# A change to a kernel

A Trainium2 kernel in Tile. Each change is traced through the code before it is run; then its result is given, and at the end why.

## The inputs

From the reference program:

~~~python
kernel_name = 'mk_flamingo_gated_d1_seqx_r4_f1fa02'
~~~

The reference program's inputs, by name, type and shape:

~~~text
x: float32 [4, 512, 512]
ctx_2048: float32 [4, 512, 512]
g_xattn: float32 [1]
g_ffn: float32 [1]
L0_xattn_ln_w: float32 [512]
L0_xattn_ln_b: float32 [512]
L0_xattn_wq: float32 [2048, 512]
L0_xattn_wq_scale: float32 []
L0_xattn_q_in_scale: float32 [512]
L0_xattn_wqx: float32 [2048, 512]
L0_xattn_wqx_scale: float32 []
L0_xattn_qx_in_scale: float32 [512]
L0_xattn_wk: float32 [1024, 512]
L0_xattn_wk_scale: float32 []
L0_xattn_k_in_scale: float32 [512]
L0_xattn_wv: float32 [1024, 512]
L0_xattn_wv_scale: float32 []
L0_xattn_v_in_scale: float32 [512]
L0_xattn_w_kv_x: float32 [2048, 512]
L0_xattn_qln_w: float32 [128]
L0_xattn_qln_b: float32 [128]
L0_xattn_kln_w: float32 [128]
L0_xattn_kln_b: float32 [128]
L0_xattn_qxln_w: float32 [128]
L0_xattn_qxln_b: float32 [128]
L0_xattn_kxln_w: float32 [128]
L0_xattn_kxln_b: float32 [128]
L0_xattn_wproj: float32 [512, 4096]
L0_xattn_proj_w_scale: float32 []
L0_xattn_proj_in_scale: float32 []
L0_xattn_proj_smooth: float32 [4096]
L0_ffn_w_gate_up: float32 [4096, 512]
L0_ffn_w_down: float32 [512, 2048]
~~~

## The kernel

This version passes the check below. Parts that the changes do not touch are left out, as marked.

~~~python
from contextlib import ExitStack
from functools import partial
import concourse.bass as bass
import concourse.tile as tile
from concourse import mybir
from concourse.masks import make_identity
from concourse._compat import with_exitstack
F32 = mybir.dt.float32
F16 = mybir.dt.float16
BF16 = mybir.dt.bfloat16
U16 = mybir.dt.uint16
AF = mybir.ActivationFunctionType
ALU = mybir.AluOpType
AX = mybir.AxisListType
PSUM = bass.MemoryType.PSUM
DRAM = bass.MemoryType.DRAM
B, S, H = 4, 512, 512
G, HPG, D = 8, 2, 128
NIC = H // 128
NT = S // 128
NCH = 2 * G * HPG
F = 2048
EPS = 1e-5
MAGIC = 1.5 * 2.0**23
ROUND7 = 1.5 * 2.0**30
FP8_TOP = 448.0 / 256.0
NUDGE = 1.0 + 2.0**-14
KVX_SCALE = 2.0**8
SHIFT_UP = 1.0 + 2.0**-10
LN_P_SCALE = 14 * 0.6931471805599453
PLAN = {
# ... lines 32 to 64 left out
class Ordered:
    on = [False]
    def __init__(self, tc, engine):
        self.tc, self.engine = tc, engine
    def __getattr__(self, name):
        f = getattr(self.engine, name)
        def call(*args, **kw):
            ins = f(*args, **kw)
            if self.on[0]:
                self.tc.keep_in_program_order(ins)
            return ins
        return call
# ... lines 77 to 94 left out
):
    nc = tc.nc
    cfg = PLAN
    v, sc, pe = [Ordered(tc, e) for e in (nc.vector, nc.scalar, nc.tensor)]
    gp, sy = nc.gpsimd, nc.sync
    const = ctx.enter_context(tc.tile_pool(name="const", bufs=1))
    dram = ctx.enter_context(tc.tile_pool(name="dram", bufs=1, space=DRAM))
    cat_d = [dram.tile([S, NCH, 128], F16, name=f"cat_d{b}") for b in range(B)]
    rsm_d = dram.tile([NCH, 128], F32, name="rsm_d")
    qx_d = [dram.tile([128, NIC, S], F16, name=f"qx_d{b}") for b in range(B)]
    ident = const.tile([128, 128], F32, name="ident")
    make_identity(nc, ident)
    ones = const.tile([128, 128], F32, name="ones")
    v.memset(ones, 1.0)
    ident16 = const.tile([128, 128], F16, name="ident16")
    v.tensor_copy(ident16, ident)
    ones16 = const.tile([128, 128], F16, name="ones16")
    v.memset(ones16, 1.0)
    lnp = const.tile([128, 1], F32, name="lnp")
    v.memset(lnp, LN_P_SCALE)
    mhalf = const.tile([128, 2, 3], F32, name="mhalf")
    v.memset(mhalf, -0.5)
    mhalf4 = const.tile([128, NT], F32, name="mhalf4")
    v.memset(mhalf4, -0.5)
    warm = const.tile([128, 1], F32, name="warm")
    sc.activation(warm, mhalf4[:, 0:1], AF.Exp)
    pp_p = ctx.enter_context(tc.tile_pool(name="pp_p", bufs=1, space=PSUM))
    keep = ctx.enter_context(ExitStack())
    xap = keep.enter_context(tc.tile_pool(name="xap", bufs=4))
    ptp = keep.enter_context(tc.tile_pool(name="ptp", bufs=3))
    attn = ctx.enter_context(ExitStack())
    pp_o = keep.enter_context(tc.tile_pool(name="pp_o", bufs=1, space=PSUM))
    zp = attn.enter_context(tc.tile_pool(name="zp", bufs=2))
    wfp = attn.enter_context(tc.tile_pool(name="wfp", bufs=4))
    def load_x(b):
        zs = []
        for tt in range(NT):
            xt = zp.tile([128, H], F32, name="xt", tag="xt", bufs=4)
            sy.dma_start(out=xt, in_=x[b * S + tt * 128 : b * S + tt * 128 + 128])
            zs.append(xt)
        return zs
    icol = const.tile([128, 4, NIC], F32, name="icol")
    sc.dma_start(out=icol, in_=in_cols)
    x_tiles = {0: load_x(0)}
    scl = const.tile([128, 8], F32, name="scl")
    sc.dma_start(out=scl[:, 0:6], in_=scales.broadcast_to((128, 6)))
    lnwb = const.tile([128, 2, NIC], F32, name="lnwb")
    sc.dma_start(out=lnwb, in_=ln_wb)
    def load_w(ty, g, ic, queue):
        wf = wfp.tile([128, 512], F32, name="wf")
        queue.dma_start(out=wf, in_=wall[ty, g, :, ic])
        return wf
    wf0 = [load_w(0, 0, ic, sc) for ic in range(NIC)]
    wb = const.tile([128, 2, 2, 384], F32, name="wb")
    sy.dma_start(out=wb, in_=qk_wb.broadcast_to((128, 2, 2, 384)))
    gt = const.tile([128, 2], F32, name="gt")
    sy.dma_start(out=gt, in_=gates.broadcast_to((128, 2)))
    smo = const.tile([128, NCH], F32, name="smo")
    sy.dma_start(out=smo, in_=smooth)
    tg = const.tile([128, 2], F32, name="tg")
    wmax = const.tile([128, 4], F32, name="wmax")
    rwmax = const.tile([128, 4], F32, name="rwmax")
    rs = const.tile([128, 4, NIC], F32, name="rs")
    lnq = const.tile([128, 2, 4, NIC], F32, name="lnq")
    sw = const.tile([128, 2, NIC, 3], F32, name="sw")
    swv = const.tile([128, 2, NIC], F32, name="swv")
    cs = const.tile([128, 4], F32, name="cs")
    rcs = const.tile([128, 4], F32, name="rcs")
    epsv = const.tile([128, 2, 2, 3], F32, name="epsv")
    rsm = const.tile([128, NCH], F32, name="rsm")
    psc = const.tile([128, 1], F32, name="psc")
# ... lines 166 to 168 left out
    def consts_first():
        m4 = const.tile([128, 4], F32, name="m4")
        v.tensor_reduce(m4, icol, AX.X, ALU.max)
        mt = pp_o.tile([128, S], F32, name="mt", tag="po", bufs=1)
        pe.transpose(mt[0:4, 0:128], m4, ident)
        v.reciprocal(rs, icol)
        yield
        mx = const.tile([4, 1], F32, name="mx4")
        v.tensor_reduce(mx, mt[0:4, 0:128], AX.X, ALU.max)
        v.tensor_scalar(rs, rs, 2.0**-8, None, ALU.mult)
        dg = const.tile([4, 4], F32, name="dg")
        v.tensor_scalar(dg, ident[0:4, 0:4], mx, None, ALU.mult)
        pe.matmul(mt[:, 128:132], ones[0:4, :], dg, start=True, stop=True)
        yield
        v.tensor_copy(wmax, mt[:, 128:132])
        yield
        v.reciprocal(rwmax, wmax)
        yield
        for dst, t in (
            (sw[:, 0, :, 0], 0),
            (sw[:, 0, :, 1], 0),
            (sw[:, 0, :, 2], 1),
            (swv[:, 0], 2),
        ):
            v.tensor_scalar(dst, icol[:, t], rwmax[:, t : t + 1], None, ALU.mult)
    def consts_ln():
        for i in range(2):
            v.tensor_tensor(
                lnq[:, i], rs, lnwb[:, i : i + 1].broadcast_to((128, 4, NIC)), ALU.mult
            )
    def consts_rest(load_rsr):
        for dst, t in ((sw[:, 1, :, 0], 3), (sw[:, 1, :, 1], 3)):
            v.tensor_scalar(dst, icol[:, t], rwmax[:, t : t + 1], None, ALU.mult)
        v.tensor_tensor(cs, wmax, scl[:, 0:4], ALU.mult)
        v.reciprocal(rsm, smo)
        v.tensor_scalar(cs, cs, 256.0, None, ALU.mult)
        v.tensor_tensor(psc, scl[:, 4:5], scl[:, 5:6], ALU.mult)
        v.reciprocal(rcs, cs)
        v.tensor_scalar(
            rsm[:, 0:16], rsm[:, 0:16], cs[:, 2:3], 2.0**-8, ALU.mult, ALU.mult
        )
        v.tensor_tensor(rcs, rcs, rcs, ALU.mult)
        v.tensor_scalar(
            rsm[:, 16:32], rsm[:, 16:32], 2.0**-8 / KVX_SCALE, None, ALU.mult
        )
        rt = pp_o.tile([128, S], F32, name="rt", tag="po", bufs=1)
        pe.transpose(rt[0:NCH, 0:128], rsm, ident)
        rr = const.tile([NCH, 128], F32, name="rr")
        v.tensor_copy(rr, rt[0:NCH, 0:128])
        sy.dma_start(out=rsm_d, in_=rr)
        for i in range(2):
            load_rsr(i)
        for ty, s, t in ((0, 0, 0), (0, 1, 0), (0, 2, 1), (1, 0, 3), (1, 1, 3)):
            for i in range(2):
                v.tensor_scalar(epsv[:, ty, i, s : s + 1], rcs[:, t : t + 1], EPS, None, ALU.mult)
    def consts_gates():
        sc.activation(tg, gt, AF.Tanh)
        v.tensor_scalar(psc, psc, tg[:, 0:1], 256.0, ALU.mult, ALU.mult)
    wsum = const.tile([128, 48], F32, name="wsum")
    with attn as ph:
        wqp = ph.enter_context(tc.tile_pool(name="wqp", bufs=4))
        qkp = ph.enter_context(tc.tile_pool(name="qkp", bufs=3))
        n_blocks = [0]
        vp = ph.enter_context(tc.tile_pool(name="vp", bufs=1))
        v_tiles = [vp.tile([128, NT, 260], F16, name=f"vv{i}") for i in range(4)]
        for t in v_tiles:
            gp.memset(t[:, :, 256:258], 1.0)
        ep = ph.enter_context(tc.tile_pool(name="ep", bufs=4))
        cp = ph.enter_context(tc.tile_pool(name="cp", bufs=2))
        sm = ph.enter_context(tc.tile_pool(name="sm", bufs=4))
        pp_s = ph.enter_context(tc.tile_pool(name="pp_s", bufs=2, space=PSUM))
# ... lines 240 to 242 left out
        def load_rsr(i):
            rsr[i] = cp.tile([128, 8, 128], F32, name="rsr", bufs=2)
            sy.dma_start(
                out=rsr[i].rearrange("p c d -> p (c d)"),
                in_=rsm_d[8 * i : 8 * i + 8].rearrange("c (o d) -> o (c d)", o=1).broadcast_to((128, 1024)),
            )
        def prep_self(b):
            t_ = xa[0, b] = xap.tile([128, NIC, 3, S], F16, name="xa")
            zs = x_tiles.pop(b, None) or load_x(b)
            yield
            mv = sm.tile([128, NT, 2], F32, name="mv1")
            for tt in range(NT):
                st = sm.tile([128, 6], F32, name="st1")
# ... lines 256 to 262 left out
            t2 = sm.tile([128, 5, NT], F32, name="t21")
# ... lines 264 to 288 left out
            def turn_x(ic):
                if b == 0 and ic > 1:
                    ps = pp_s.tile([128, 2, S], F32, name="ps_s")[:, 0]
                else:
                    ps = pp_o.tile(
# ... lines 294 to 302 left out
            def scale(ic, ts=range(4)):
                if ts[0]:
                    yb = ybs[ic]
                elif b == 0 and ic == 2:
                    yb = ep.tile([128, 4, S], BF16, name="yb", tag="e", bufs=2)
                else:
                    yb = zp.tile([128, 4, S], BF16, name="yb", tag="yb", bufs=2)
# ... lines 310 to 316 left out
            def clip(ic):
                v.tensor_scalar(ybs[ic], ybs[ic], -FP8_TOP, FP8_TOP, ALU.max, ALU.min)
            def nudge(ic):
                yh = yhs[ic] = ybs[ic].bitcast(F16)
                v.tensor_scalar(yh, ybs[ic], NUDGE, None, ALU.mult)
            def fp8(ic):
                yh = yhs[ic]
                yx = zp.tile([128, S], F16, name="yx", tag="yx", bufs=2)
                v.tensor_scalar(
                    t_[:, ic].bitcast(U16), yh[:, 0:3].bitcast(U16), ROUND7, ROUND7, ALU.add, ALU.subtract
                )
                v.tensor_scalar(
                    yx.bitcast(U16), yh[:, 3].bitcast(U16), ROUND7, ROUND7, ALU.add, ALU.subtract
                )
                sy.dma_start(out=qx_d[b][:, ic], in_=yx)
# ... lines 332 to 337 left out
            if b:
                todo = [(f, ic) for f, ic in todo if ic >= 0 and f is not none]
            if b == 0:
                todo = todo[:4] + [(scale, 0), (scale, 1), (scale, 2)] + [
# ... lines 342 to 347 left out
        def prep_cross():
            def load(b):
                t_ = xa[1, b] = xap.tile([128, NIC, 3, S], F16, name="xa")
                sy.dma_start(out=t_[:, :, 0], in_=qx_d[b])
                cf = []
                for ic in range(NIC):
                    c = zp.tile([128, S], F32, name="cf", tag="xt", bufs=4)
                    sy.dma_start(out=c, in_=ctxT[b, ic * 128 : ic * 128 + 128])
                    cf.append(c)
                return t_, cf
            for b in range(B):
                t_, cf = load(b)
                yield
                for ic in range(NIC):
                    sc.copy(t_[:, ic, 1], cf[ic])
                    (gp if cfg["cl"][ic] == "p" else v).tensor_tensor(t_[:, ic, 2], cf[ic], t_[:, ic, 1], ALU.subtract)
                    yield
        def prep_w(ty, g, wf, mul="v", low="v"):
            wq = wts[ty, g] = wqp.tile([128, NIC, 2, 512], F16, name="wq")
            ms = sm.tile([128, NIC, 3], F32, name="ms", bufs=2)
            def mean(ic):
                if mul == "s":
                    for s in range(3):
                        jk = zp.tile([128, 128], F32, name="jk", tag="jk", bufs=2)
                        sc.activation(
                            jk, wf[ic][:, s * 128 : s * 128 + 128], AF.Copy, accum_out=ms[:, ic, s : s + 1]
                        )
                    return
                v.tensor_reduce(
                    ms[:, ic],
                    wf[ic][:, 0:384].rearrange("p (s d) -> p s d", d=128),
                    AX.X,
                    ALU.add,
                    negate=True,
                )
            def shift(ic):
                v.scalar_tensor_tensor(
                    ms[:, ic], ms[:, ic], (-1.0 if mul == "s" else 1.0) / 128, sw[:, ty, ic], ALU.mult, ALU.mult
                )
            def scale(ic):
                w = wf[ic][:, 384:512]
                sc.activation(w, w, AF.Copy, scale=swv[:, ty, ic : ic + 1])
                for s in range(3):
                    w = wf[ic][:, s * 128 : s * 128 + 128]
                    a, m = sw[:, ty, ic, s : s + 1], ms[:, ic, s : s + 1]
                    if mul == "s":
                        sc.activation(w, w, AF.Identity, scale=a, bias=m)
                    else:
                        v.tensor_scalar(w, w, a, m, ALU.mult, ALU.add)
            def split(ic):
                sc.copy(wq[:, ic, 0], wf[ic])
                (gp if low == "p" else v).tensor_tensor(
                    wq[:, ic, 1], wf[ic], wq[:, ic, 0], ALU.subtract
                )
            steps = [(f, ic) for ic in range(NIC) for f in (mean, shift, scale, split)]
            if mul == "s":
                steps = [(f, ic) for f in (mean, shift) for ic in range(NIC)]
                steps += [(f, ic) for ic in range(NIC) for f in (scale, split)]
            for f, ic in steps:
                f(ic)
                yield
        class Block:
            def __init__(self, ty, g, b):
                self.ty, self.g, self.b = ty, g, b
                self.qk = qkp.tile([128, NT, 6, 128], F16, name="qk")
                self.v = v_tiles[n_blocks[0] % 4]
                n_blocks[0] += 1
            def proj_mm(self, pr, groups):
                xt, wq = xa[self.ty, self.b], wts[self.ty, self.g]
                if self.ty == 0:
                    parts = [(0, 256, 0), (256, 384, 1), (384, 512, 2)]
                    parts = [(a, z, ((t, 0), (t, 1))) for a, z, t in parts]
                else:
                    parts = [(0, 256, ((0, 0), (0, 1))), (256, 512, ((1, 0), (1, 1), (2, 0)))]
                for tiles in groups:
                    for a, z, terms in parts:
                        for ic in range(NIC):
                            for i in tiles:
                                tk = slice((pr * 2 + i) * 128, (pr * 2 + i + 1) * 128)
                                for t, h in terms:
                                    pe.matmul(
                                        self.ps[:, i, a:z],
                                        xt[:, ic, t, tk],
                                        wq[:, ic, h, a:z],
                                        start=(ic == 0 and (t, h) == terms[0]),
                                        stop=(ic == NIC - 1 and (t, h) == terms[-1]),
                                    )
            def proj_sq(self, i):
                for s in range(3):
                    jk = zp.tile([128, 128], F32, name="jk", tag="jk", bufs=2)
                    sc.activation(
                        jk,
                        self.ps[:, i, s * 128 : s * 128 + 128],
                        AF.Square,
                        accum_out=self.ss[:, 0, i, s : s + 1],
                    )
            def proj_var(self):
                ss = self.ss
                v.scalar_tensor_tensor(
                    ss[:, 1], ss[:, 0], 1.0 / 128, epsv[:, self.ty], ALU.mult, ALU.add
                )
                gp.tensor_tensor(ss[:, 2], ss[:, 1], mhalf, ALU.pow)
            def proj_vh(self, pr):
                sc.copy(self.v[:, pr * 2 : pr * 2 + 2, 128:256], self.ps[:, :, 384:512])
            def proj_out(self, pr):
                ty, ps = self.ty, self.ps
                z = zp.tile([128, 2, 384], F32, name="z", tag="z", bufs=3)
                v.tensor_tensor(
                    z, ps[:, :, 0:384], wb[:, 0, ty : ty + 1].broadcast_to((128, 2, 384)), ALU.mult
                )
                vt = self.v[:, pr * 2 : pr * 2 + 2]
                v.tensor_tensor(vt[:, :, 0:128], ps[:, :, 384:512], vt[:, :, 128:256], ALU.subtract)
                return z
            def proj_norm(self, z):
                ty, ss = self.ty, self.ss
                for i in range(2):
                    for s in range(3):
                        yield
                        zz = z[:, i, s * 128 : s * 128 + 128]
                        v.scalar_tensor_tensor(
                            zz,
                            zz,
                            ss[:, 2, i, s : s + 1],
                            wb[:, 1, ty, s * 128 : s * 128 + 128],
                            ALU.mult,
                            ALU.add,
                        )
            def proj_split(self, z, low=None):
                hl = self.hl = zp.tile([128, 2, 2, 384], F16, name="hl", tag="hl", bufs=2)
                sc.copy(hl[:, :, 0], z)
                (low or gp).tensor_tensor(hl[:, :, 1], z, hl[:, :, 0], ALU.subtract)
            def proj_turn(self, pr):
                hl = self.hl
                sy.dma_start_transpose(
                    self.qk[:, pr * 2 : pr * 2 + 2].rearrange("p t c q -> p (t c) q"),
                    hl.rearrange("p i a b -> p (i a b)"),
                )
        class Unit:
            def __init__(self, blk, j):
                self.blk, self.j = blk, j
                self.pt = ptp.tile([128, 2, 2, NT, 256], F16, name="pt")
                self.ob = cp.tile([128, NT, 128], BF16, name="ob")
                self.ps, self.dg, self.po, self.e = {}, {}, {}, {}
            def scores(self, h):
                qk, j = self.blk.qk, self.j
                ps = self.ps[h] = pp_s.tile([128, NT, 256], F32, name="ps_s")
                for t in range(NT):
                    for n, (kc, qc) in enumerate(((2, j), (2, j + 3), (5, j))):
                        pe.matmul(
                            ps[:, t],
                            qk[:, t, kc],
                            qk[:, 2 * h : 2 * h + 2, qc],
                            start=(t % 2 == 0 and n == 0),
                            stop=False,
                            skip_group_check=True,
                        )
            def top(self, h):
                self.mx = sm.tile([128, 256], F32, name="mx", bufs=2)
                v.tensor_reduce(self.mx, self.ps[h].rearrange("p t q -> p q t"), AX.X, ALU.max)
            def top_turn(self):
                self.mt = pp_o.tile([128, 2, 128], F32, name="mt", tag="rb", bufs=1)
                for i in range(2):
                    pe.transpose(self.mt[:, i], self.mx[:, i * 128 : i * 128 + 128], ident)
            def shift(self, h):
                nm = sm.tile([128, 2, 2], F32, name="nm", bufs=4)
                v.tensor_reduce(nm[:, 0], self.mt, AX.X, ALU.max, negate=True)
                v.scalar_tensor_tensor(nm[:, 1], nm[:, 0], SHIFT_UP, nm[:, 0], ALU.mult, ALU.min)
                dg = self.dg[h] = sm.tile([128, 2, 128], F16, name="dg", bufs=2)
                for i in range(2):
                    v.tensor_scalar(dg[:, i], ident16, nm[:, 1, i : i + 1], None, ALU.mult)
            def shift_mm(self, h):
                ps, dg = self.ps[h], self.dg.pop(h)
                for i in range(2):
                    pe.matmul(
                        ps[:, 2 * i : 2 * i + 2],
                        ones16,
                        dg.rearrange("p (o i) q -> p o (i q)", o=1).broadcast_to((128, 2, 256)),
                        start=False,
                        stop=True,
                        skip_group_check=True,
                    )
            def exps(self, h):
                e = self.e[h] = ep.tile([128, NT, 256], F32, name="e", bufs=2)
                sc.activation(e, self.ps.pop(h), AF.Exp, bias=lnp)
                sc.copy(self.pt[:, h, 0], e)
            def low(self, h, engine):
                e = self.e.pop(h)
                for i in range(2):
                    t = slice(2 * i, 2 * i + 2)
                    engine.tensor_tensor(self.pt[:, h, 1, t], e[:, t], self.pt[:, h, 0, t], ALU.subtract)
            def pv(self, h):
                vv, pt = self.blk.v, self.pt
                po = self.po[h] = pp_o.tile([128, 2, 132], F32, name="po", tag="po", bufs=1)
                for i in range(2):
                    q = slice(i * 128, i * 128 + 128)
                    for t in range(NT):
                        for n, (pl, a, z) in enumerate(((0, 128, 257), (0, 0, 128), (1, 128, 257))):
                            pe.matmul(
                                po[:, i, 0 : z - a],
                                pt[:, h, pl, t, q],
                                vv[:, t, a:z],
                                start=(t == 0 and n == 0),
                                stop=(t == NT - 1 and n == 2),
                                skip_group_check=True,
                            )
            def evac(self, h):
                blk, po = self.blk, self.po.pop(h)
                c = blk.ty * 16 + blk.g * 2 + self.j
                r = sm.tile([128, 2], F32, name="r", bufs=4)
                v.reciprocal(r, po[:, :, 128])
                yield
                for i in range(2):
                    v.scalar_tensor_tensor(
                        self.ob[:, 2 * h + i], po[:, i, 0:128], r[:, i : i + 1], rsr[c // 8][:, c % 8], ALU.mult, ALU.mult
                    )
                    yield
            def quant(self):
                ob = self.ob
                v.tensor_scalar(ob, ob, -FP8_TOP, FP8_TOP, ALU.max, ALU.min)
                yield
                oh = self.oh = cp.tile([128, NT, 128], F16, name="oh")
                v.tensor_scalar(oh, ob, NUDGE, None, ALU.mult)
                yield
                v.tensor_scalar(
                    oh.bitcast(U16), oh.bitcast(U16), ROUND7, ROUND7, ALU.add, ALU.subtract
                )
                yield
            def store(self):
                blk = self.blk
                c = blk.ty * 16 + blk.g * 2 + self.j
                sc.dma_start(
                    out=cat_d[blk.b][:, c].rearrange("(t p) d -> p t d", p=128),
                    in_=self.oh,
                )
        def weights(groups):
            todo = [(ty, g, ic) for ty, g in groups for ic in range(NIC)]
            got = []
            def load():
                if todo:
                    got.append(load_w(*todo.pop(0), sc))
            load()
            yield
            load()
            yield
            for ty, g in groups:
                n = 0
                for _ in prep_w(ty, g, got, "v", cfg["l3"][g] if ty == 0 else "v"):
                    n += 1
                    if n % 4 == 0:
                        load()
                    if n % 4 in (3, 0):
                        yield
                del got[:NIC]
        def abs_sums():
            wt = None
            for i in range(49):
                if wt is not None:
                    sc.activation(wt, wt, AF.Abs, accum_out=wsum[:, i - 1 : i])
                if i < 48:
                    src = (wgu if i < 32 else wdn).rearrange("p a b -> p (a b)")
                    wt = zp.tile([128, 512], F32, name="wt", tag="xt", bufs=4)
                    sc.dma_start(out=wt, in_=src[:, i % 32 * 512 : i % 32 * 512 + 512])
                yield
        def run(gen):
            if gen is not None:
                for _ in gen:
                    pass
        order = [(0, int(cfg["ord"][i]), int(cfg["ord"][i + 1])) for i in range(0, len(cfg["ord"]), 2)]
        order += [(ty, g, b) for ty in range(2) for g in range(G - 2 * ty) for b in range(B) if (ty, g, b) not in order]
        order += [(1, g, b) for b in range(B) for g in range(G - 2, G)]
        blocks = {}
        def pair_block(k):
            m = k // 2
            if m not in blocks:
                blocks[m] = Block(*order[m])
            return blocks[m]
        n_steps = 2 * len(order)
        groups = [(ty, g) for ty in range(2) for g in range(G)]
        n_self = 2 * G * B
        def go(gen, n=1):
            for _ in range(n):
                next(gen, None)
        plan = {}
        def put(gen, point, n=1):
            plan.setdefault(point, []).append((gen, n))
        LEAD = 3
        def background(point):
            for gen, n in plan.pop(point, ()):
                go(gen, n)
        units = {}
        prev, turn = [], []
        def together(a, b):
            a, b = iter(a), iter(b)
            live = True
            while live:
                live = next(a, 0) is None
                live = (next(b, 0) is None) or live
        def proj(k, groups=((0,), (1,))):
            blk = pair_block(k)
            if 0 in groups[0]:
                if k == 1:
                    blk.ps = pp_s.tile([128, 2, 512], F32, name="ps_s")
                else:
                    blk.ps = pp_p.tile([128, 2, 512], F32, name="ps_p", tag="pp")
                blk.ss = sm.tile([128, 3, 2, 3], F32, name="ss")
            blk.proj_mm(k % 2, groups)
            return blk, k % 2
        halves = []
        def step(s, k):
            u = units[s] = Unit(blocks[s // 2], s % 2) if s >= 0 else None
            p = prev.pop() if prev else None
            norm = iter(())
            if turn:
                turn.pop()()
            for h in range(2):
                n = 2 * s + h
                before = units[(n - 1) // 2] if n >= 1 else None
                two = units[(n - 2) // 2] if n >= 2 else None
                if before:
                    before.exps((n - 1) % 2)
                    before.low((n - 1) % 2, v if s >= n_steps - cfg["vl"] else gp)
                if h == 0:
                    if p:
                        p[0].proj_sq(1)
                        p[0].proj_vh(p[1])
                elif 0 <= k < n_steps:
                    pair_block(k).proj_sq(0)
                background(5 * s + 2 * h + LEAD)
                if u:
                    u.scores(h)
                if h == 0 and p:
                    z = p[0].proj_out(p[1])
                    p[0].proj_var()
                    norm = p[0].proj_norm(z)
                if u:
                    u.top(h)
                if two:
                    two.pv(n % 2)
                if u:
                    u.top_turn()
                if h == 0:
                    background(5 * s + 1 + LEAD)
                go(norm, 3)
                if u:
                    u.shift(h)
                if 0 <= k < n_steps:
                    proj(k, ((h,),))
                if u:
                    u.shift_mm(h)
                if h:
                    background(5 * s + 3 + LEAD)
                together(norm if h else iter([]), two.evac(n % 2) if two else ())
                if h and two:
                    run(two.quant())
                    two.store()
                    units.pop((n - 2) // 2)
            if p:
                p[0].proj_split(z)
                turn.append(partial(p[0].proj_turn, p[1]))
            if 0 <= k < n_steps:
                prev.append((pair_block(k), k % 2))
            background(5 * s + 4 + LEAD)
        Ordered.on[0] = True
        a, w, c = prep_self(0), prep_w(0, 0, wf0, "v", "p"), consts_first()
        go(a, 2)
        go(c)
        go(a)
        go(c)
        go(a)
        go(c)
        go(a)
        go(c, 2)
        go(a, 2)
        consts_ln()
        go(w)
        go(a)
        go(w)
        go(a)
        go(w)
        go(a)
        go(w, 2)
        go(a)
        go(w)
        go(a, 2)
        go(w)
        go(a, 4)
        go(w)
        go(a)
        run(w)
        go(a, 2)
        w1, w2 = [
            prep_w(0, g, [load_w(0, g, ic, sy) for ic in range(NIC)], cfg[f"m{g}"], cfg[f"l{g}"])
            for g in (1, 2)
        ]
        a1, a2, a3 = [prep_self(b) for b in range(1, B)]
        sc.activation(wb[:, :, :, 0:256], wb[:, :, :, 0:256], AF.Copy, scale=D**-0.5)
        blk, ps, ss, z = pair_block(0), {}, {}, {}
        def part(name, i=None):
            if name == "P":
                if i == 2:
                    prev.append(proj(2))
                    prev[0][0].proj_sq(0)
                else:
                    proj(i, ((0, 1),) if i == 0 else ((0,), (1,)))
                    ps[i], ss[i] = blk.ps, blk.ss
                return
            if name == "R":
                return consts_rest(load_rsr)
            blk.ps, blk.ss = ps[i], ss[i]
            if name == "Q":
                blk.proj_sq(0)
                blk.proj_sq(1)
            elif name == "H":
                blk.proj_vh(i)
            elif name == "V":
                blk.proj_var()
            elif name == "O":
                z[i] = blk.proj_out(i)
            elif name == "N":
                run(blk.proj_norm(z[i]))
            elif name == "S":
                blk.proj_split(z[i], v)
                blk.proj_turn(i)
        streams = dict(a=a, w1=w1, a1=a1, w2=w2, a2=a2, a3=a3)
        for k_, gen in streams.items():
            for point in cfg[k_]:
                put(gen, point)
        background(-100)
        for i, act in enumerate(cfg["anch"]):
            part(act[0], int(act[1]) if act[1:] else None)
            background(i - 99)
        blk.ps = blk.ss = None
        w, c = weights(groups[3:]), prep_cross()
        for point in cfg["w3"]:
            put(w, point)
        for s in range(20, n_steps):
            put(w, 5 * s + 3)
        for s in range(n_steps - 46, n_steps - 22, 4):
            put(w, 5 * s + 1)
        for b in range(B):
# ... lines 788 to 791 left out
        w = abs_sums()
        for s in range(n_self + 4, n_steps):
            put(w, 5 * s + 3)
        consts_gates()
        wp = [None] * 3
        cats, early = {}, {}
        def load_cat(i):
            if i in (0, 1):
                pool, tag = wqp, "wq"
            else:
                pool, tag = (ptp, "pt") if (i - 2) % 4 else (xap, "xa")
            cats[i] = pool.tile([128, NCH, 128], F16, name="cat", tag=tag)
            sy.dma_start_transpose(
                cats[i], cat_d[i // NT][i % NT * 128 : i % NT * 128 + 128].rearrange("t c d -> t (c d)")
            )
        def proj2_mm(ps, t, chunks=range(NCH)):
            for c in chunks:
                pe.matmul(
                    ps, cats[t][:, c], wp[c // 12][:, c % 12], start=(c == 0), stop=(c == NCH - 1)
                )
        for point in range(-5, LEAD):
            background(point)
        for s in range(n_steps):
            Ordered.on[0] = cfg["p0"] <= s < n_steps - 3
            if s in (36, 68):
                load_rsr(s // 32 + 1)
            if s == 3:
                step(-1, 6)
            step(s, s + 3 if s < 3 else s + 4)
            to_go = n_steps - s
            if to_go in (16, 12, 8):
                i = 4 - to_go // 4
                wp[i] = xap.tile([128, 12, H], F16, name="wp", tag="xa")
# ... lines 825 to 830 left out
            if to_go == 4:
                load_cat(2)
                ps = pp_p.tile([128, 2, 512], F32, name="ps_p", tag="pp")
                early.update({0: ps[:, 0], 1: ps[:, 1]})
            if to_go == 3:
                early[2] = pp_o.tile([128, 512], F32, name="ps_t", tag="rb", bufs=1)
            for i, chunks in cfg["early"].get(str(to_go), ()):
                proj2_mm(early[i], i, range(*chunks))
        for point in sorted(plan):
            background(point)
        last = units[n_steps - 1]
        last.exps(1)
        last.low(1, v)
        for h in range(2):
            last.pv(h)
            run(last.evac(h))
        run(last.quant())
        last.store()
        for to_go in (0, -1):
            for i, chunks in cfg["early"].get(str(to_go), ()):
                proj2_mm(early[i], i, range(*chunks))
        Ordered.on[0] = False
    with ExitStack() as ph:
        ffp = ph.enter_context(tc.tile_pool(name="ffp", bufs=1, side="right"))
        x1p = ph.enter_context(tc.tile_pool(name="x1p", bufs=2, side="right"))
        sm = ph.enter_context(tc.tile_pool(name="sm2", bufs=4, side="right"))
        stg = ph.enter_context(ExitStack())
        wtp = stg.enter_context(tc.tile_pool(name="wtp", bufs=cfg["wb"], side="right"))
        pj = ph.enter_context(tc.tile_pool(name="pj", bufs=2, space=PSUM, side="right"))
        pa = ph.enter_context(tc.tile_pool(name="pa", bufs=2, space=PSUM, side="right"))
        gu = ffp.tile([128, NIC, 2 * F], BF16, name="gu")
        dn = ffp.tile([128, F // 128, H], BF16, name="dn")
        ws_ = const.tile([128, 2], F32, name="ws_")
        th = const.tile([128, 2], F32, name="th")
        def scales_of_weights():
            tot = sm.tile([128, 2], F32, name="tot")
            v.tensor_reduce(tot[:, 0:1], wsum[:, 0:32], AX.X, ALU.add)
            v.tensor_reduce(tot[:, 1:2], wsum[:, 32:48], AX.X, ALU.add)
            pt_ = pj.tile([128, 2], F32, name="ptot", tag="pj")
            pe.matmul(pt_, ones, tot, start=True, stop=True)
            v.tensor_scalar(ws_[:, 0:1], pt_[:, 0:1], 1.0 / (2 * F * H), EPS, ALU.mult, ALU.max)
            v.tensor_scalar(ws_[:, 1:2], pt_[:, 1:2], 1.0 / (F * H), EPS, ALU.mult, ALU.max)
            v.reciprocal(th, ws_)
        loads = []
        def load_wt():
            i = len(loads)
            if i < 24:
                k = int(i >= 16)
                o = (i - 16 * k) * 1024
                src = (wdn if k else wgu).rearrange("p a b -> p (a b)")[:, o : o + 1024]
                wt = wtp.tile([128, 1024], F32, name="wt2")
                sy.dma_start(out=wt, in_=src)
                loads.append(wt)
        def ternary(i):
            k = int(i >= 16)
# ... lines 886 to 891 left out
            if i % cfg["tn"] == 0:
                v.tensor_scalar(dst, wt, MAGIC, None, ALU.subtract)
            else:
                sc.activation(dst, wt, AF.Copy, bias=-MAGIC)
            yield
        x1s, nts, scs = {}, {}, {}
        def proj2(t):
            xt = x1p.tile([128, H], F32, name="xt2", bufs=3)
            sy.dma_start(out=xt, in_=x[t * 128 : t * 128 + 128])
            if t in early:
                ps = early[t]
            else:
                ps = pj.tile([128, H], F32, name="psj", tag="pj")
                proj2_mm(ps, t)
            x1 = x1p.tile([128, H], F32, name="x1", bufs=B * NT)
            v.scalar_tensor_tensor(x1, ps, psc, xt, ALU.mult, ALU.add)
            st = sm.tile([128, 6], F32, name="st2")
            v.bn_stats(st, x1)
            mv = sm.tile([128, 2], F32, name="mv2")
            v.bn_aggr(mv, st)
            t2 = sm.tile([128, 4], F32, name="t22")
# ... lines 913 to 916 left out
            z = x1p.tile([128, H], F32, name="z2", bufs=2)
# ... lines 918 to 923 left out
            s2 = sm.tile([128, 2], F32, name="s2", bufs=B * NT)
# ... lines 925 to 927 left out
            n = x1p.tile([128, H], BF16, name="n")
            v.tensor_scalar(n, z, MAGIC, None, ALU.subtract)
            nt = x1p.tile([128, NIC, 128], BF16, name="nt", bufs=B * NT)
# ... lines 931 to 941 left out
        tiles, terns = [], []
# ... lines 943 to 964 left out
        pu = ph.enter_context(tc.tile_pool(name="pu", bufs=2, space=PSUM))
        hp = ph.enter_context(tc.tile_pool(name="hp", bufs=2))
        def gate_up(t):
            h = hp.tile([128, F], F32, name="h")
            s2 = scs[t]
            mx = sm.tile([128, 8], F32, name="mx")
            for fc in range(4):
                ga = pa.tile([128, 512], F32, name="ga")
                ub = pu.tile([128, 512], F32, name="ub")
# ... lines 974 to 982 left out
                sl = hp.tile([128, 512], F32, name="sl")
# ... lines 984 to 993 left out
            hq = hp.tile([128, F], BF16, name="hq")
            sc.activation(h, h, AF.Copy, scale=mx[:, 6:7], bias=MAGIC)
            v.tensor_scalar(hq, h, MAGIC, None, ALU.subtract)
            ht = hp.tile([128, F // 128, 128], BF16, name="ht", bufs=4)
            sy.dma_start_transpose(ht, hq)
            return ht
        def down(t, ht):
            ps = pj.tile([128, H], F32, name="psd", tag="pj")
            for c in range(F // 128):
                pe.matmul(ps, ht[:, c], dn[:, c], start=(c == 0), stop=(c == F // 128 - 1))
            o = hp.tile([128, H], F32, name="o")
            v.scalar_tensor_tensor(o, ps, scs[t][:, 1:2], x1s[t], ALU.mult, ALU.add)
            sy.dma_start(out=out[t * 128 : t * 128 + 128], in_=o)
# ... lines 1007 to 1018 left out
_OUTS = [((B * S, H), "float32")]
# ... lines 1020 to 1022 left out
    def rows(w):
        n, o, i = w.shape
        return w.transpose(0, 2, 1).reshape(n, i // 128, 128, o).transpose(0, 2, 1, 3)
# ... lines 1026 to 1054 left out
def kernel(**inputs):
# ... lines 1056 to 1062 left out
    for i, a in enumerate(_layout(inputs)):
        a = _np.ascontiguousarray(a)
        arrays[f"in_{i}_dram"] = a
        args.append(nc.dram_tensor(f"in_{i}_dram", a.shape, _mybir.dt.from_np(a.dtype), kind="ExternalInput").ap())
    for i, (shape, dtype) in enumerate(_OUTS):
        dt = _mybir.dt.from_np(_np.dtype(dtype))
        args.append(nc.dram_tensor(f"out_{i}_dram", shape, dt, kind="ExternalOutput").ap())
# ... lines 1070 to 1075 left out
~~~

## The check

Each version is built for the chip and then run in the instruction-level simulator with its race detector on. The run must end, and the outputs must be finite and agree with the reference within bounds. A version can fail by a data race, a semaphore race, a deadlock, NaN or inf, wrong values, a read of memory that it has not written, or a refusal by the build. The simulator fills memory that was never written with NaN and refuses most reads of bytes that still belong to an earlier tile. Tile gives a tile its slot at its first write; tiles of one tag take their slots in the order in which the code first writes them, while other ready work may be reordered; a deadlock over slots is found when the kernel is built.

## Change 1, to the kernel above

~~~diff
--- before.py
+++ after.py
@@ -412,54 +412,62 @@
                 self.qk = qkp.tile([128, NT, 6, 128], F16, name="qk")
                 self.v = v_tiles[n_blocks[0] % 4]
                 n_blocks[0] += 1
-            def proj_mm(self, pr, groups):
+        class Pair:
+            def __init__(self, k):
+                blk = pair_block(k)
+                self.ty, self.g, self.b, self.qk, self.v = blk.ty, blk.g, blk.b, blk.qk, blk.v
+                self.pr = k % 2
+                if k == 1:
+                    ps = pp_s.tile([128, 2, 512], F32, name="ps_s")
+                    self.ps = [ps[:, 0], ps[:, 1]]
+                else:
+                    self.ps = [pp_p.tile([128, 512], F32, name="ps_p", tag=f"pp{i}") for i in range(2)]
+                self.ss = sm.tile([128, 3, 2, 3], F32, name="ss")
+            def mm(self, tiles):
                 xt, wq = xa[self.ty, self.b], wts[self.ty, self.g]
                 if self.ty == 0:
                     parts = [(0, 256, 0), (256, 384, 1), (384, 512, 2)]
                     parts = [(a, z, ((t, 0), (t, 1))) for a, z, t in parts]
                 else:
                     parts = [(0, 256, ((0, 0), (0, 1))), (256, 512, ((1, 0), (1, 1), (2, 0)))]
-                for tiles in groups:
-                    for a, z, terms in parts:
-                        for ic in range(NIC):
-                            for i in tiles:
-                                tk = slice((pr * 2 + i) * 128, (pr * 2 + i + 1) * 128)
-                                for t, h in terms:
-                                    pe.matmul(
-                                        self.ps[:, i, a:z],
-                                        xt[:, ic, t, tk],
-                                        wq[:, ic, h, a:z],
-                                        start=(ic == 0 and (t, h) == terms[0]),
-                                        stop=(ic == NIC - 1 and (t, h) == terms[-1]),
-                                    )
-            def proj_sq(self, i):
+                for a, z, terms in parts:
+                    for ic in range(NIC):
+                        for i in tiles:
+                            tk = slice((self.pr * 2 + i) * 128, (self.pr * 2 + i + 1) * 128)
+                            for t, h in terms:
+                                pe.matmul(
+                                    self.ps[i][:, a:z],
+                                    xt[:, ic, t, tk],
+                                    wq[:, ic, h, a:z],
+                                    start=(ic == 0 and (t, h) == terms[0]),
+                                    stop=(ic == NIC - 1 and (t, h) == terms[-1]),
+                                )
+            def sq(self, i):
                 for s in range(3):
                     jk = zp.tile([128, 128], F32, name="jk", tag="jk", bufs=2)
                     sc.activation(
                         jk,
-                        self.ps[:, i, s * 128 : s * 128 + 128],
+                        self.ps[i][:, s * 128 : s * 128 + 128],
                         AF.Square,
                         accum_out=self.ss[:, 0, i, s : s + 1],
                     )
-            def proj_var(self):
+            def var(self):
                 ss = self.ss
                 v.scalar_tensor_tensor(
                     ss[:, 1], ss[:, 0], 1.0 / 128, epsv[:, self.ty], ALU.mult, ALU.add
                 )
                 gp.tensor_tensor(ss[:, 2], ss[:, 1], mhalf, ALU.pow)
-            def proj_vh(self, pr):
-                sc.copy(self.v[:, pr * 2 : pr * 2 + 2, 128:256], self.ps[:, :, 384:512])
-            def proj_out(self, pr):
-                ty, ps = self.ty, self.ps
-                z = zp.tile([128, 2, 384], F32, name="z", tag="z", bufs=3)
-                v.tensor_tensor(
-                    z, ps[:, :, 0:384], wb[:, 0, ty : ty + 1].broadcast_to((128, 2, 384)), ALU.mult
-                )
-                vt = self.v[:, pr * 2 : pr * 2 + 2]
-                v.tensor_tensor(vt[:, :, 0:128], ps[:, :, 384:512], vt[:, :, 128:256], ALU.subtract)
-                return z
-            def proj_norm(self, z):
-                ty, ss = self.ty, self.ss
+            def vh(self, i):
+                sc.copy(self.v[:, self.pr * 2 + i, 128:256], self.ps[i][:, 384:512])
+            def out(self, i):
+                ty, ps = self.ty, self.ps[i]
+                if i == 0:
+                    self.z = zp.tile([128, 2, 384], F32, name="z", tag="z", bufs=3)
+                v.tensor_tensor(self.z[:, i], ps[:, 0:384], wb[:, 0, ty], ALU.mult)
+                vt = self.v[:, self.pr * 2 + i]
+                v.tensor_tensor(vt[:, 0:128], ps[:, 384:512], vt[:, 128:256], ALU.subtract)
+            def norm(self):
+                ty, z, ss = self.ty, self.z, self.ss
                 for i in range(2):
                     for s in range(3):
                         yield
@@ -472,14 +480,13 @@
                             ALU.mult,
                             ALU.add,
                         )
-            def proj_split(self, z, low=None):
-                hl = self.hl = zp.tile([128, 2, 2, 384], F16, name="hl", tag="hl", bufs=2)
+            def split(self, low=None):
+                hl = zp.tile([128, 2, 2, 384], F16, name="hl", tag="hl", bufs=2)
+                z = self.z
                 sc.copy(hl[:, :, 0], z)
                 (low or gp).tensor_tensor(hl[:, :, 1], z, hl[:, :, 0], ALU.subtract)
-            def proj_turn(self, pr):
-                hl = self.hl
                 sy.dma_start_transpose(
-                    self.qk[:, pr * 2 : pr * 2 + 2].rearrange("p t c q -> p (t c) q"),
+                    self.qk[:, self.pr * 2 : self.pr * 2 + 2].rearrange("p t c q -> p (t c) q"),
                     hl.rearrange("p i a b -> p (i a b)"),
                 )
         class Unit:
@@ -630,7 +637,7 @@
         plan = {}
         def put(gen, point, n=1):
             plan.setdefault(point, []).append((gen, n))
-        LEAD = 3
+        LEAD = 9
         def background(point):
             for gen, n in plan.pop(point, ()):
                 go(gen, n)
@@ -642,70 +649,58 @@
             while live:
                 live = next(a, 0) is None
                 live = (next(b, 0) is None) or live
-        def proj(k, groups=((0,), (1,))):
-            blk = pair_block(k)
-            if 0 in groups[0]:
-                if k == 1:
-                    blk.ps = pp_s.tile([128, 2, 512], F32, name="ps_s")
-                else:
-                    blk.ps = pp_p.tile([128, 2, 512], F32, name="ps_p", tag="pp")
-                blk.ss = sm.tile([128, 3, 2, 3], F32, name="ss")
-            blk.proj_mm(k % 2, groups)
-            return blk, k % 2
-        halves = []
         def step(s, k):
             u = units[s] = Unit(blocks[s // 2], s % 2) if s >= 0 else None
             p = prev.pop() if prev else None
-            norm = iter(())
-            if turn:
-                turn.pop()()
+            split = turn.pop() if turn else None
+            q = Pair(k) if k < n_steps else None
             for h in range(2):
                 n = 2 * s + h
                 before = units[(n - 1) // 2] if n >= 1 else None
                 two = units[(n - 2) // 2] if n >= 2 else None
+                background(5 * s + 2 * h + LEAD)
                 if before:
                     before.exps((n - 1) % 2)
                     before.low((n - 1) % 2, v if s >= n_steps - cfg["vl"] else gp)
-                if h == 0:
-                    if p:
-                        p[0].proj_sq(1)
-                        p[0].proj_vh(p[1])
-                elif 0 <= k < n_steps:
-                    pair_block(k).proj_sq(0)
-                background(5 * s + 2 * h + LEAD)
                 if u:
                     u.scores(h)
-                if h == 0 and p:
-                    z = p[0].proj_out(p[1])
-                    p[0].proj_var()
-                    norm = p[0].proj_norm(z)
-                if u:
                     u.top(h)
                 if two:
                     two.pv(n % 2)
                 if u:
                     u.top_turn()
+                    u.shift(h)
                 if h == 0:
-                    background(5 * s + 1 + LEAD)
-                go(norm, 3)
-                if u:
-                    u.shift(h)
-                if 0 <= k < n_steps:
-                    proj(k, ((h,),))
+                    if p:
+                        p.sq(1)
+                        p.vh(1)
+                    if split:
+                        split()
+                elif q:
+                    q.sq(0)
+                    q.vh(0)
+                if q:
+                    q.mm((h,))
                 if u:
                     u.shift_mm(h)
-                if h:
-                    background(5 * s + 3 + LEAD)
-                together(norm if h else iter([]), two.evac(n % 2) if two else ())
-                if h and two:
-                    run(two.quant())
-                    two.store()
-                    units.pop((n - 2) // 2)
-            if p:
-                p[0].proj_split(z)
-                turn.append(partial(p[0].proj_turn, p[1]))
-            if 0 <= k < n_steps:
-                prev.append((pair_block(k), k % 2))
+                background(5 * s + 1 + 2 * h + LEAD)
+                if h == 0:
+                    if p:
+                        p.out(1)
+                        p.var()
+                    if two:
+                        run(two.evac(0))
+                else:
+                    together(p.norm() if p else (), two.evac(1) if two else ())
+                    if p:
+                        turn.append(p.split)
+                    if two:
+                        run(two.quant())
+                        two.store()
+                        units.pop((n - 2) // 2)
+                    if q:
+                        q.out(0)
+                        prev.append(q)
             background(5 * s + 4 + LEAD)
         Ordered.on[0] = True
         a, w, c = prep_self(0), prep_w(0, 0, wf0, "v", "p"), consts_first()
@@ -741,33 +736,30 @@
         ]
         a1, a2, a3 = [prep_self(b) for b in range(1, B)]
         sc.activation(wb[:, :, :, 0:256], wb[:, :, :, 0:256], AF.Copy, scale=D**-0.5)
-        blk, ps, ss, z = pair_block(0), {}, {}, {}
+        pairs = {}
         def part(name, i=None):
-            if name == "P":
-                if i == 2:
-                    prev.append(proj(2))
-                    prev[0][0].proj_sq(0)
-                else:
-                    proj(i, ((0, 1),) if i == 0 else ((0,), (1,)))
-                    ps[i], ss[i] = blk.ps, blk.ss
-                return
             if name == "R":
                 return consts_rest(load_rsr)
-            blk.ps, blk.ss = ps[i], ss[i]
-            if name == "Q":
-                blk.proj_sq(0)
-                blk.proj_sq(1)
-            elif name == "H":
-                blk.proj_vh(i)
-            elif name == "V":
-                blk.proj_var()
-            elif name == "O":
-                z[i] = blk.proj_out(i)
+            if name == "P":
+                pairs[i] = Pair(i)
+                pairs[i].mm((0, 1))
+                if i == 2:
+                    prev.append(pairs[i])
+            if name == "Q" or (name == "P" and i == 2):
+                for t in range(1 if i == 2 else 2):
+                    pairs[i].sq(t)
+            if name == "H" or (name == "P" and i == 2):
+                for t in range(1 if i == 2 else 2):
+                    pairs[i].vh(t)
+            if name == "O" or (name == "P" and i == 2):
+                for t in range(1 if i == 2 else 2):
+                    pairs[i].out(t)
+            if name == "V":
+                pairs[i].var()
             elif name == "N":
-                run(blk.proj_norm(z[i]))
+                run(pairs[i].norm())
             elif name == "S":
-                blk.proj_split(z[i], v)
-                blk.proj_turn(i)
+                pairs[i].split(v)
         streams = dict(a=a, w1=w1, a1=a1, w2=w2, a2=a2, a3=a3)
         for k_, gen in streams.items():
             for point in cfg[k_]:
@@ -776,7 +768,6 @@
         for i, act in enumerate(cfg["anch"]):
             part(act[0], int(act[1]) if act[1:] else None)
             background(i - 99)
-        blk.ps = blk.ss = None
         w, c = weights(groups[3:]), prep_cross()
         for point in cfg["w3"]:
             put(w, point)
@@ -815,9 +806,9 @@
             Ordered.on[0] = cfg["p0"] <= s < n_steps - 3
             if s in (36, 68):
                 load_rsr(s // 32 + 1)
-            if s == 3:
-                step(-1, 6)
-            step(s, s + 3 if s < 3 else s + 4)
+            if s in (0, 2):
+                step(-1, s + 3 + s // 2)
+            step(s, s + 4 if s < 2 else s + 5)
             to_go = n_steps - s
             if to_go in (16, 12, 8):
                 i = 4 - to_go // 4
@@ -830,8 +821,7 @@
                 load_cat(1)
             if to_go == 4:
                 load_cat(2)
-                ps = pp_p.tile([128, 2, 512], F32, name="ps_p", tag="pp")
-                early.update({0: ps[:, 0], 1: ps[:, 1]})
+                early.update({i: pp_p.tile([128, 512], F32, name="ps_p", tag=f"pp{i}") for i in range(2)})
             if to_go == 3:
                 early[2] = pp_o.tile([128, 512], F32, name="ps_t", tag="rb", bufs=1)
             for i, chunks in cfg["early"].get(str(to_go), ()):
~~~

### Trace

**Step 1. Hunks in order.**
- H1: `Block` keeps `qk` and `v`. A new `Pair` holds `ps` (a list of two one-bank tiles tagged `pp0`/`pp1`, or halves of a `ps_s` tile for k=1), `ss` and `z`. `mm`, `sq`, `vh` and `out` work per tile i.
- H2: `split` makes `hl`, fills it and issues the DMA transpose at once.
- H3: `LEAD` goes from 3 to 9.
- H4: `step` is reordered. `Pair(k)` is made at the top; tile 0 is evacuated in its own step and tile 1 in the next; the whole split moves one step later.
- H5: `part` works on `pairs`, and `P2` now also does `vh(0)` and `out(0)`.
- H6: the loop calls `step(-1, 3)` at s=0, `step(-1, 6)` at s=2, and otherwise s+4, then s+5.
- H7: `early[0]` and `early[1]` become `pp0`/`pp1` tiles.

**Step 2. PSUM space.** `pp_p` was one two-bank tile and is now two tags of [128,512] F32, 2 KiB each, so again two banks. `pp_s` has 2 bufs of 4 KiB, four banks. `pp_o` has `po` and `rb`: each is at most 2 KiB, one bank each. The sum is 8 of 8, unchanged.

**Step 3. Accumulation flags.** Each `mm` part starts its own group in a bank: columns 0:256, then 256:384, then 384:512. A later `start` clears the bits of the whole bank. The Trainium skill's PSUM page says bits are cleared, not data, so the hazard is an open earlier group. The loop `for a, z, terms in parts` is outermost, so a group is finished before the next starts. With tiles (0,1) interleaved, the two live in different banks.

**Step 4. Which pairs run when?** `P2` leaves pair 2 in `prev`.
- s=0: `step(-1,3)` finishes pair 2 and queues its split. `step(0,4)` splits 2 and finishes 3.
- s=1: `step(1,5)` splits 3 and finishes 4.
- s=2: `step(-1,6)` splits 4 and finishes 5; `step(2,7)` splits 5 and finishes 6.
- s=3: `step(3,8)` splits 6.

Pairs 3, 4, 5, 6, 7, 8 follow without a gap. Is `qk` whole before `scores`? Unit 2 needs pairs 2 and 3, split in steps 0 and 1. Unit 4 needs 4 and 5, split by step 2. In the middle, pair k is split in step k-3, so unit 2m finds pair 2m+1 split in step 2m-2. The last pair, 127, is split in step 124; unit 126 needs it. All precede in code, so Tile orders them.

**Step 5. Reuse of `qk` and `v`.** `qkp` has 3 slots. Block m is first written in step 2m-3; block m-3 is last read by `scores` in step 2m-5. `v_tiles` rotates by 4: `vh(0)` of pair 2m runs in step 2m-5, and unit 2m-7's last `pv` is in step 2m-6. At the start, pair 8 writes tile 0 in step 3, and unit 1's `pv(1)` is in step 2. Both reuses come after the last read.

**Step 6. Can `pp0`/`pp1` deadlock with one slot each?** Both tiles are named before the old `pp1` tile is read, but a slot is given at the first write. For `pp0`, pair k-1 does `sq(0)`, `vh(0)` and `out(0)` before its step ends, and `mm((0,))` of pair k comes in the next step. For `pp1`, `p.sq(1)`, `p.vh(1)` and `p.out(1)` are in half 0, and `q.mm((1,))` is in half 1. Every reader precedes the next writer in code.

**Step 7. `z`, `hl`, `ss`.** `z` of pair k lives from the end of step k-5 to half 0 of step k-3; pair k+2's is first written at the end of k-3. Two are alive, with 3 bufs. `hl` has 2 bufs and is used at once. `ss` has the pool's 4 and lives two steps. `var` reads both `sq` columns: `sq(0)` is in step k-5 and `sq(1)` earlier in step k-4. `norm` follows `var`.

**Step 8. Operands.** `wb[:, 0, ty]` is [128,384], `z[:, i]` the same, and `ps[:, 0:384]` the same. Each VectorE instruction has one PSUM input. `vh` runs before `out` for each i, so `vt[:, 128:256]` is written. GpSimd only touches `ss`, `z`, `hl` and other SBUF tiles.

**Step 9. Attention order in a half.** PE: scores, pv, top_turn, mm, shift_mm. `scores` needs a `ps_s` slot, and `before.exps` precedes it. `shift` follows `top_turn` directly, so `rb` is released sooner. `pv(1)` needs `po`, freed by `run(two.evac(0))` in half 0. `together` drains both generators. No cycle appears here.

**Step 10. Does LEAD move weights past their readers?** Before, pair k ran in step k-4, so points up to 5k-16 preceded its first matmul. Now it runs in step k-5, where the first half's point is 5(k-5)+9 = 5k-16. The same points precede. For pair 3, points through 8 run before the loop; for pair 7 (step 2), point 19 is again the last before `mm`.

**Step 11. Points that moved inside a step.** Point 5k-14 used to follow the second matmul; now it precedes it, and precedes `exps` on ScalarE. A first write of `wq` there, waiting for that matmul, could close a cycle. The printed users of that residue are `put(w, 5*s + 1)` for s=82, 86, ..., 102, beside pairs 85, 89, ..., 105. A group's last pair in this range is 87, 95 or 103, so no such point meets a group's last matmul. The `w3` and cross points are left out.

**Step 12. Background tiles of tag `po`.** A `turn_x` between `pv` and `evac` could cycle on an ordered engine. Such gaps existed before; now they hold residues 0 and 2 instead of 4 and 1. The points of a1 to a3, `p0` and `turn_x`'s tag are left out, so this remains open.

**Step 13. `P2`.** `out(0)` on VectorE now waits for pair 2's matmuls, which need pair 0's readers gone. `anch` is left out; if O0 came after P2 this would stall, though that order would be unnatural.

**Step 14. Tail.** Pair 127's last PSUM read is in step 123. `early` takes `pp0`/`pp1` after step 124, with indices 0 and 1 kept. `abs_sums` has 60 points for 49 advances.

**Step 15. Weighing.** No printed line gives a fault in data, space or flags. The riskiest access is the second tile's `q.mm((1,))` into the single `pp1` slot, closed by `p.out(1)` in half 0. What could go wrong is a slot deadlock from left-out plan points. The forecast is a pass.

Verdict before the run: it passes the check (chance of passing: 75 in 100).

### Result

The version passed the check.

## Why change 1 passed

A near version failed with a data race:

~~~text
PsumBankConflict: PSUM bank conflict (core 0): DVE READ(ps_p_782) and the earlier PE WRITE(ps_p_624) both use PSUM bank 1, partitions 0-31, and nothing orders them: the earlier instruction is PE instruction #235 and engine DVE is only synchronized with PE instructions through #211.
Prior Instruction I-637 :  PE Matmult out=[dt.float32@ps_p_624_set:[[512, 128], [1, 256]]] in=[dt.float16@wq_341_set+2560:[[4096, 128], [1, 256]], dt.float16@xa_179_set+3200:[[6144, 128], [1, 128]]] start_tensor_calc=False stop_tensor_calc=False tile_size=(128, 128) tile_position=(0, 0) ldweights=False 
[cut]
~~~

From that version to this one (the hunks that bear on the fault; 7 others are left out):

~~~diff
--- before.py
+++ after.py
@@ -413,5 +413,16 @@
                 self.v = v_tiles[n_blocks[0] % 4]
                 n_blocks[0] += 1
-            def proj_mm(self, pr, tiles):
+        class Pair:
+            def __init__(self, k):
+                blk = pair_block(k)
+                self.ty, self.g, self.b, self.qk, self.v = blk.ty, blk.g, blk.b, blk.qk, blk.v
+                self.pr = k % 2
+                if k == 1:
+                    ps = pp_s.tile([128, 2, 512], F32, name="ps_s")
+                    self.ps = [ps[:, 0], ps[:, 1]]
+                else:
+                    self.ps = [pp_p.tile([128, 512], F32, name="ps_p", tag=f"pp{i}") for i in range(2)]
+                self.ss = sm.tile([128, 3, 2, 3], F32, name="ss")
+            def mm(self, tiles):
                 xt, wq = xa[self.ty, self.b], wts[self.ty, self.g]
                 if self.ty == 0:
@@ -638,19 +650,9 @@
                 live = next(a, 0) is None
                 live = (next(b, 0) is None) or live
-        def proj(k, tiles):
-            blk = pair_block(k)
-            if 0 in tiles:
-                if k == 1:
-                    ps = pp_s.tile([128, 2, 512], F32, name="ps_s")
-                    blk.ps = [ps[:, 0], ps[:, 1]]
-                else:
-                    blk.ps = [pp_p.tile([128, 512], F32, name="ps_p", tag=f"pp{i}") for i in range(2)]
-                blk.ss = sm.tile([128, 3, 2, 3], F32, name="ss")
-            blk.proj_mm(k % 2, tiles)
         def step(s, k):
             u = units[s] = Unit(blocks[s // 2], s % 2) if s >= 0 else None
             p = prev.pop() if prev else None
             split = turn.pop() if turn else None
-            k = k if 0 <= k < n_steps else None
+            q = Pair(k) if k < n_steps else None
             for h in range(2):
                 n = 2 * s + h
@@ -671,14 +673,13 @@
                 if h == 0:
                     if p:
-                        p[0].proj_sq(1)
-                        p[0].proj_vh(p[1], 1)
+                        p.sq(1)
+                        p.vh(1)
                     if split:
                         split()
-                elif k is not None:
-                    blk = pair_block(k)
-                    blk.proj_sq(0)
-                    blk.proj_vh(k % 2, 0)
-                if k is not None:
-                    proj(k, (h,))
+                elif q:
+                    q.sq(0)
+                    q.vh(0)
+                if q:
+                    q.mm((h,))
                 if u:
                     u.shift_mm(h)
@@ -686,20 +687,19 @@
                 if h == 0:
                     if p:
-                        p[0].proj_out(p[1], 1)
-                        p[0].proj_var()
-                        z, ss = p[0].z, p[0].ss
+                        p.out(1)
+                        p.var()
                     if two:
                         run(two.evac(0))
                 else:
-                    together(p[0].proj_norm(z, ss) if p else (), two.evac(1) if two else ())
+                    together(p.norm() if p else (), two.evac(1) if two else ())
                     if p:
-                        turn.append(partial(p[0].proj_split, p[1], z))
+                        turn.append(p.split)
                     if two:
                         run(two.quant())
                         two.store()
                         units.pop((n - 2) // 2)
-                    if k is not None:
-                        blk.proj_out(k % 2, 0)
-                        prev.append((blk, k % 2))
+                    if q:
+                        q.out(0)
+                        prev.append(q)
             background(5 * s + 4 + LEAD)
         Ordered.on[0] = True
~~~

The easiest place to break is half 0 of `step`. There `q.mm((h,))` starts pair k, and only afterwards `p.out(1)` and `p.var()` read pair k-1's second tile and its sums. They stay right because `q = Pair(k)` builds its own `self.ps` and `self.ss`, so `p` keeps pair k-1's.

The near version stored both on the Block, which two pairs share. For odd k, `proj(k, (h,))` in half 0 rebound `blk.ps` and `blk.ss`. The later `p[0].proj_out(p[1], 1)` then took pair k's new `pp1` tile, which `proj(k, (1,))` writes only in half 1.

The message fits: DVE reads ps_p_782, the earlier PE write is to ps_p_624, both in bank 1. The write's offset `xa_179_set+3200` decodes to tokens starting at 128, so tile 1 of an even pair, likely pair 2, with ps_p_782 likely pair 3's. A read of an unwritten tile picks up no wait for the old tile's matmul, so DVE was synchronized only through #211, short of #235.

The deciding rule comes from code and message: Tile orders accesses by the tile object named, so each read must still name its own pair's tile. The PSUM page agrees that a PE write and a VectorE read of one bank and quadrant must be kept apart.

On a chip. No chip run of this version is shown, and a pass in the simulator leaves that open.

The trace in hindsight. The forecast was right. Steps 6 and 7 decided it: they order `p.out(1)` before `q.mm((1,))` and `sq` before `var`. They assume `p` still names its own tiles; the trace never tests that shared Block fields were replaced by `Pair`, the real risk.

Step 1: "the whole split moves one step later" is false. The copies stay in step k-3, and the transpose moves from k-2 to k-3. Step 3: "columns 0:256, then 256:384, then 384:512" holds only for `self.ty == 0`; otherwise the groups are 0:256 and 256:512. Its conclusion stands.

Steps 11, 12 and 13 rested partly on left-out plan points, `turn_x` and `anch`; the pass settles their deadlock doubts for this build.

To carry over. When a software-pipelining change lets the next stage start before the previous stage's last reads, check that each read's object field still names the old stage's tile and is not rebound by the new stage in between.
